# A change to a kernel

A Trainium2 kernel in raw Bass. Each change is traced through the code before it is run; then its result is given, and at the end why.

## The inputs

From the reference program:

~~~python
kernel_name = 'mk_cond_resid_d2_seqx_r8_168db9'
~~~

The reference program's inputs, by name, type and shape:

~~~text
x: float32 [16, 128, 128]
fside_Bx8_0: float32 [16, 8]
condB_sharedgateprob: float32 [16]
itok_B_0_8: int32 [16]
L0_cond_Wg: float32 [8, 128, 512]
L0_cond_Wu: float32 [8, 128, 512]
L0_cond_Wd: float32 [8, 512, 128]
L0_cond_Sg: float32 [128, 512]
L0_cond_Su: float32 [128, 512]
L0_cond_Sd: float32 [512, 128]
L1_cond_W1: float32 [10, 128, 32]
L1_cond_b1: float32 [10, 32]
L1_cond_W2: float32 [10, 32, 128]
L1_cond_b2: float32 [10, 128]
L1_cond_gamma: float32 [10, 128]
L1_cond_beta: float32 [10, 128]
~~~

## The kernel

This version passes the check below. Parts that the changes do not touch are left out, as marked.

~~~python
from contextlib import ExitStack
import concourse.bass as bass
from concourse import mybir
P = 128
B, S, D = 16, 128, 128
NE, F = 9, 512
CHUNKS = F // P
TILES = 4
BATCHES = B // TILES
N = BATCHES * S
A = 32
TALL = 64
STACK = 3 * A + 2
BLOCK = 32
BLOCKS = P // BLOCK
PAIRS = BATCHES // 2
LANGS = 10
LAG = 3
END_LAG = 6
LN_EPS = 1e-5
STATS = 9
WARM_UP = 8
GATES = B * NE
W_COLS = 3 * F
HIDDEN_SLOTS = 3
W_SLOTS = 6
GX_SLOTS = 8
GX_EARLY = 18
HALF = N // 2
SPLIT = 4
W_SCALE = 64.0
X_SCALE = 8.0
H_SCALE = 32.0
HIDDEN_RESCALE = H_SCALE / (W_SCALE * X_SCALE)
OUT_RESCALE = 1.0 / (W_SCALE * H_SCALE)
F32 = mybir.dt.float32
F16 = mybir.dt.float16
I32 = mybir.dt.int32
ALU = mybir.AluOpType
ACT = mybir.ActivationFunctionType
GROUPS = [(t, e) for e in range(NE) for t in (0, 1)] + [(2, e) for e in range(NE)] + [(3, e) for e in range(NE)]
WHOLE = [(t, e, f, 0, N) for t, e in GROUPS[:len(GROUPS) - SPLIT] for f in range(CHUNKS)]
HALVES = [(TILES - 1, e, f, at, HALF) for at in (0, HALF) for e in range(NE - SPLIT, NE) for f in range(CHUNKS)]
STEPS = WHOLE + HALVES
LAST = len(STEPS) - 1
def group_of(n):
    return GROUPS.index(STEPS[n][:2])
def down_at(n):
    return n + LAG + min(max(n - len(WHOLE) - len(HALVES) // 2, 0), END_LAG - LAG)
DOWN_OF = {down_at(n): n for n in range(LAST + 1)}
def last_step(t, at):
    return max(n for n, s in enumerate(STEPS) if s[0] == t and s[3] <= at < s[3] + s[4])
def down_step(t, at):
    return down_at(last_step(t, at))
JOBS = [(0, 0, BATCHES, down_step(0, 0) + 1), (1, 0, BATCHES, down_step(0, 0) + 21),
        (2, 0, BATCHES, down_step(2, 0) + 1), (TILES - 1, 0, BATCHES // 2, down_step(TILES - 1, 0) + 1)]
TAIL = (TILES - 1, BATCHES // 2, BATCHES // 2)
LATE_OUT = (len(JOBS) - 1, JOBS[-1][2] - 1)
MOVED = len(JOBS) - 1
def in_at(j):
    return 1 if j < MOVED else 2
def back_at(j):
    return 6
def stats_at(j):
    return back_at(j) + (2 if j < MOVED else 1)
BEFORE = [sum(job[2] for job in JOBS[:j]) for j in range(len(JOBS) + 1)]
GX_AT = {}
for g in range(2, len(GROUPS)):
    for q in range(BATCHES):
        ahead = max(g - GX_EARLY, 0) * BATCHES + q if g >= GX_EARLY else 0
        at = CHUNKS * (GX_EARLY - 1) - 1 + ahead * 3 // 4 if g >= GX_EARLY else CHUNKS * (g - 1) - 1 + q
        if g == 2:
            at = CHUNKS + min(q, 2)
        GX_AT.setdefault(at, []).append((g, q))
FIRST_W = [(0, HALF), (F, F + HALF), (HALF, F), (F + HALF, 2 * F), (2 * F, W_COLS)]
W_AT = {2 * CHUNKS * e + s: (e + 1, third) for e in range(NE - 1)
        for third, s in enumerate((4, 6, 8) if e == 0 else (2, 4, 6))}
def hi_count(e, third):
    return len(FIRST_W) - 1 + 3 * (e - 1) + third + 1
def lo_count(e, third):
    return len(FIRST_W) + 3 * (e - 1) + third + 1
X_AFTER = {1: 3, 2: lo_count(2, 2), 3: lo_count(3, 2)}
def build(nc, xT, weights, gates, language, w1, w2b2, b1, affine, out):
    with ExitStack() as ctx:
        def sb(name, shape, dt):
            return ctx.enter_context(nc.sbuf_tensor(name, shape, dt))
        def bank(name):
            return ctx.enter_context(nc.psum_tensor(name, [P, N], F32))
        def sem(name):
            return ctx.enter_context(nc.semaphore(name))
        x_full = sb("x_full", [P, TILES * N], F32)
        x_hi = sb("x_hi", [P, TILES * N], F16)
        x_lo = sb("x_lo", [P, TILES * N], F16)
        gx_hi = sb("gx_hi", [P, GX_SLOTS * N], F16)
        gx_lo = sb("gx_lo", [P, GX_SLOTS * N], F16)
        w_full = sb("w_full", [P, W_SLOTS * W_COLS], F32)
        w_hi = sb("w_hi", [P, NE * W_COLS], F16)
        w_lo = sb("w_lo", [P, NE * W_COLS], F16)
        warm = sb("warm", [P, F], F16)
        gates_in = sb("gates_in", [P, GATES], F32)
        rest = sb("rest", [P, B], F32)
        coef = sb("coef", [P, NE * B], F32)
        silu = sb("silu", [P, 2 * N], F32)
        hidden = sb("hidden", [P, HIDDEN_SLOTS * N], F32)
        h_hi = sb("h_hi", [P, CHUNKS * N], F16)
        h_lo = sb("h_lo", [P, CHUNKS * N], F16)
        ident = sb("ident", [P, P], F32)
        ids = sb("ids", [1, B], I32)
        w1_sb = sb("w1_sb", [P, BATCHES * A], F32)
        w2b2_sb = sb("w2b2_sb", [P, PAIRS * D], F32)
        b1_sb = sb("b1_sb", [P, 1], F32)
        affine_sb = sb("affine_sb", [P, B * 2 * D], F32)
        x2T = sb("x2T", [P, N], F32)
        x2_blocks = sb("x2_blocks", [P, N], F32)
        adapt_h = sb("adapt_h", [P, PAIRS * S], F32)
        h_full = sb("h_full", [A, N], F32)
        h_stack = sb("h_stack", [STACK, N], F16)
        w2_full = sb("w2_full", [STACK, BATCHES * D], F32)
        w2_stack = sb("w2_stack", [STACK, BATCHES * D], F16)
        x2 = sb("x2", [P, N], F32)
        x2_beta = sb("x2_beta", [P, N], F32)
# ... lines 122 to 127 left out
        minus_half = sb("minus_half", [P, BATCHES], F32)
        gate_ps = [bank("gate_ps0"), bank("gate_ps1")]
        up_ps = [bank("up_ps0"), bank("up_ps1")]
        moe_ps = [bank("moe_ps0"), bank("moe_ps1")]
# ... lines 132 to 136 left out
        tail_in_ps = [adapt_ps, moe_ps[1]]
        tail_x2_ps = [x2_ps, gate_ps[1]]
        tail_y_ps = [gate_ps[0], up_ps[0]]
        first_gates_loaded = sem("first_gates_loaded")
        gates_loaded = sem("gates_loaded")
        ids_loaded = sem("ids_loaded")
        x0_loaded = [sem(f"x0_loaded{half}") for half in range(2)]
        x_loaded = [sem(f"x_loaded{t}") for t in range(1, TILES)]
        w0_loaded = [sem(f"w0_loaded{i}") for i in range(len(FIRST_W))]
# ... lines 146 to 153 left out
        w_first_hi_ready = sem("w_first_hi_ready")
        x_hi_ready = sem("x_hi_ready")
        x_lo_ready = sem("x_lo_ready")
# ... lines 157 to 159 left out
        w_lo_ready = sem("w_lo_ready")
        gx_hi_ready = sem("gx_hi_ready")
        gx_lo_ready = sem("gx_lo_ready")
        gate_done = sem("gate_done")
        up_done = sem("up_done")
        down_done = sem("down_done")
        silu_ready = sem("silu_ready")
        hidden_ready = sem("hidden_ready")
        h_hi_ready = sem("h_hi_ready")
        h_lo_ready = sem("h_lo_ready")
# ... lines 170 to 193 left out
        result_ready = sem("result_ready")
        def cols(tensor, index, width, rows=P):
            return tensor[0:rows, index * width:(index + 1) * width]
        def full_third(e, third):
            return cols(w_full, e % W_SLOTS * 3 + third, F)
        def expert_w(tensor, e, third, f):
            return cols(tensor, (e * 3 + third) * CHUNKS + f, P)
        def adapter_count(t):
            return 16 * BATCHES * (6 * (t + 1) if t < last_tile else 6 * t + 3)
        def fourth(tensor, q):
            return tensor[q * A:(q + 1) * A]
        def stacked(tensor, q, width, rows=TALL):
            low = q % 2 * TALL
            return tensor[low:low + rows, q // 2 * width:(q // 2 + 1) * width]
        def stats_of(q):
            return cols(stats, q, STATS)
        def gx_part(tensor, g, q):
            return cols(tensor, (g % GX_SLOTS) * BATCHES + q, S)
        def moe_bank(t, at):
            return moe_ps[0] if at > 0 else moe_ps[t % 2]
        def h_slot(tensor, n):
            width = STEPS[n][4]
            low = n % (CHUNKS * N // width) * width
            return tensor[:, low:low + width]
        def silu_slot(n):
            return silu[:, n % 2 * N:n % 2 * N + STEPS[n][4]]
        def hidden_slot(n):
            return hidden[:, n % HIDDEN_SLOTS * N:n % HIDDEN_SLOTS * N + STEPS[n][4]]
        gx_order = [(g, q) for g in (0, 1) for q in range(BATCHES)] + [gq for n in sorted(GX_AT) for gq in GX_AT[n]]
        gx_count = {gq: i + 1 for i, gq in enumerate(gx_order)}
        block = ctx.enter_context(nc.Block())
        @block.sync
        def _(sp):
            def load_first(i):
                low, high = FIRST_W[i]
                sp.dma_start(w_full[:, low:high], weights[0, :, low:high]).then_inc(w0_loaded[i], 16)
            load_first(0)
            sp.dma_start(cols(x_full, 0, HALF), xT[0, :, 0:HALF]).then_inc(x0_loaded[0], 16)
            for i in (1, 2, 3):
                load_first(i)
                if i == 1:
                    sp.dma_start(gates_in[:, 2 * B:], gates[:, 2 * B:]).then_inc(gates_loaded, 16)
            sp.dma_start(cols(x_full, 1, N), xT[1]).then_inc(x_loaded[0], 16)
            load_first(4)
            for e in range(1, NE):
                if e >= W_SLOTS:
                    sp.wait_ge(w_lo_ready, lo_count(e - W_SLOTS, 2))
                sp.dma_start(cols(w_full, e % W_SLOTS, W_COLS), weights[e]).then_inc(w_loaded[e - 1], 16)
                if e in (2, 3):
                    sp.dma_start(cols(x_full, e, N), xT[e]).then_inc(x_loaded[e - 1], 16)
            sp.dma_start(ids[:, :], language).then_inc(ids_loaded, 16)
            sp.wait_ge(ids_loaded, 16)
            def load_adapter(t):
                for q in range(BATCHES):
                    lang = sp.value_load(ids[0:1, t * BATCHES + q:t * BATCHES + q + 1], min_val=0, max_val=LANGS - 1)
                    one = bass.ds(lang, 1)
                    sp.dma_start(cols(w1_sb, q, A), w1[one].rearrange("l h a -> (l h) a")).then_inc(adapter_loaded, 16)
                    w2b2_q = w2b2[one].rearrange("l a h -> (l a) h")
                    if t == last_tile:
                        sp.dma_start(stacked(w2b2_sb, q, D, A + 1), w2b2_q).then_inc(adapter_loaded, 16)
                    else:
                        w2_q = cols(w2_full, q, D, STACK)
                        sp.dma_start(w2_q[0:A], w2b2_q[0:A]).then_inc(adapter_loaded, 16)
                        sp.dma_start(w2_q[A:2 * A], w2b2_q[0:A]).then_inc(adapter_loaded, 16)
                        sp.dma_start(w2_q[2 * A:STACK - 1], w2b2_q).then_inc(adapter_loaded, 16)
                        sp.dma_start(w2_q[STACK - 1:STACK], w2b2_q[A:A + 1]).then_inc(adapter_loaded, 16)
                    sp.dma_start(fourth(b1_sb, q)[:, 0:1], b1[one].rearrange("l a o -> (l a) o")).then_inc(adapter_loaded, 16)
            load_adapter(0)
            for b in range(B):
                lang = sp.value_load(ids[0:1, b:b + 1], min_val=0, max_val=LANGS - 1)
                sp.dma_start(cols(affine_sb, b, 2 * D),
                             affine[bass.ds(lang, 1)].to_broadcast([P, 2 * D])).then_inc(affine_loaded, 16)
            def move_blocks(j):
                sp.wait_ge(blocks_ready, j + 1)
                if j > 0:
                    sp.wait_ge(x2_beta_ready, j)
                    sp.wait_ge(y_ready, BEFORE[j])
                for i in range(BLOCKS):
                    for k in range(BLOCKS):
                        to = x2[k * BLOCK:(k + 1) * BLOCK, :].rearrange("p (q h) -> p q h", h=D)
                        of = x2_blocks[i * BLOCK:(i + 1) * BLOCK, :].rearrange("p (q s) -> p q s", s=S)
                        sp.dma_start(to[:, :, i * BLOCK:(i + 1) * BLOCK],
                                     of[:, :, k * BLOCK:(k + 1) * BLOCK]).then_inc(x2_moved, 16)
            for j, (t, first, count, _) in enumerate(JOBS):
                if j < MOVED:
                    move_blocks(j)
                if t < last_tile:
                    sp.wait_ge(back_done, j + 1)
                    load_adapter(t + 1)
                sp.wait_ge(result_ready, BEFORE[j + 1])
                sp.dma_start(out[t, :, first:first + count].rearrange("s b h -> s (b h)"),
                             result[:, t * N + first * S:t * N + (first + count) * S]).then_inc(stored, 16)
            sp.wait_ge(result_ready, B - 1)
            sp.dma_start(out[last_tile, :, BATCHES - 2], cols(result, B - 2, S)).then_inc(stored, 16)
            sp.wait_ge(stored, 16 * (len(JOBS) + 2))
        @block.tensor
        def _(pe):
            def gate(n):
                t, e, f, at, width = STEPS[n]
                hi, lo, psum = expert_w(w_hi, e, 0, f), expert_w(w_lo, e, 0, f), gate_ps[n % 2][:, 0:width]
                x_at = slice(t * N + at, t * N + at + width)
                if f == 0 and t == 0 and e > 0:
                    pe.wait_ge(w_hi_ready, hi_count(e, 0))
                if n == CHUNKS // 2:
                    pe.wait_ge(w_hi_ready, 2)
                if n > 1:
                    pe.wait_ge(silu_ready, n - 1)
                if n == 0:
                    pe.wait_ge(w_first_hi_ready, 1)
                    pe.wait_ge(x_hi_ready, 2)
                nc.tensor.matmul(psum, hi, x_hi[:, x_at], start=True, stop=False)
                if n == 0:
                    pe.wait_ge(x_lo_ready, 2)
                nc.tensor.matmul(psum, hi, x_lo[:, x_at], start=False, stop=False)
                if f == 0 and t == 0 and e > 0:
                    pe.wait_ge(w_lo_ready, lo_count(e, 0))
                if n in (0, CHUNKS // 2):
                    pe.wait_ge(w_lo_ready, 1 if n == 0 else 3)
                nc.tensor.matmul(psum, lo, x_hi[:, x_at], start=False, stop=True).then_inc(gate_done, 1)
            def up(n):
                t, e, f, at, width = STEPS[n]
                g, last_q = group_of(n), (at + width) // S - 1
                hi, lo, psum = expert_w(w_hi, e, 1, f), expert_w(w_lo, e, 1, f), up_ps[n % 2][:, 0:width]
                gx_at = slice(g % GX_SLOTS * N + at, g % GX_SLOTS * N + at + width)
                if f == 0 and t == 0 and e > 0:
                    pe.wait_ge(w_hi_ready, hi_count(e, 1))
                if n in (0, CHUNKS // 2):
                    pe.wait_ge(w_hi_ready, 1 if n == 0 else 3)
                if f == 0:
                    pe.wait_ge(gx_hi_ready, gx_count[g, last_q])
                if n > 1:
                    pe.wait_ge(hidden_ready, n - 1)
                nc.tensor.matmul(psum, hi, gx_hi[:, gx_at], start=True, stop=False)
                if f == 0:
                    pe.wait_ge(gx_lo_ready, gx_count[g, last_q])
                nc.tensor.matmul(psum, hi, gx_lo[:, gx_at], start=False, stop=False)
                if f == 0 and t == 0 and e > 0:
                    pe.wait_ge(w_lo_ready, lo_count(e, 1))
                if n in (0, CHUNKS // 2):
                    pe.wait_ge(w_lo_ready, 2 if n == 0 else 4)
                nc.tensor.matmul(psum, lo, gx_hi[:, gx_at], start=False, stop=True).then_inc(up_done, 1)
            def down(n):
                t, e, f, at, width = STEPS[n]
                hi, lo, psum = expert_w(w_hi, e, 2, f), expert_w(w_lo, e, 2, f), moe_bank(t, at)[:, at:at + width]
                hi_slot, lo_slot = h_slot(h_hi, n), h_slot(h_lo, n)
                if f == 0 and t == 0:
                    pe.wait_ge(w_lo_ready, lo_count(e, 2) if e > 0 else len(FIRST_W))
                if f == 0 and e == 0 and t > 1:
                    pe.wait_ge(x2T_ready, t - 1)
                if f == 0 and at > 0:
                    pe.wait_ge(x2T_ready, 3)
                start = f == 0 and e == (NE - SPLIT if at > 0 else 0)
                stop = e == NE - 1 and f == CHUNKS - 1
                pe.wait_ge(h_hi_ready, n + 1)
                nc.tensor.matmul(psum, hi, hi_slot, start=start, stop=False)
                nc.tensor.matmul(psum, lo, hi_slot, start=False, stop=False)
                pe.wait_ge(h_lo_ready, n + 1)
                nc.tensor.matmul(psum, hi, lo_slot, start=False, stop=stop).then_inc(down_done, 1)
            def adapter_in(j):
                t, first, count, _ = JOBS[j]
                pe.wait_ge(x2T_ready, j + 1)
                pe.wait_ge(adapter_loaded, adapter_count(t))
                if j > 0:
                    pe.wait_ge(y_ready, BEFORE[j])
                for q in range(first, first + count):
                    last = nc.tensor.matmul(fourth(adapt_ps, q)[:, 0:S], cols(w1_sb, q, A), cols(x2T, q, S),
                                            start=True, stop=True, tile_position=(0, q * A))
                last.then_inc(adapt_done, 1)
                if j < MOVED:
                    return
                pe.wait_ge(consts_ready, 1)
                for q in range(first, first + count):
                    last = nc.tensor.transpose(cols(x2_ps, q, S), cols(x2T, q, S), ident[:, :])
                last.then_inc(x2_transposed, 1)
            def adapter_back(j):
                _, first, count, _ = JOBS[j]
                pe.wait_ge(ones_ready, 3)
                if j < MOVED:
                    pe.wait_ge(w2_lower_ready, j + 1)
                    pe.wait_ge(h_others_ready, 2 * (j + 1))
                    for q in range(BATCHES):
                        last = nc.tensor.matmul(cols(x2_ps, q, D), cols(h_stack, q, S, STACK), cols(w2_stack, q, D, STACK),
                                                start=True, stop=True)
                    last.then_inc(back_done, 1)
                    return
                pe.wait_ge(adapt_h_ready, count)
                pe.wait_ge(x2_ready, 1)
                for q in range(first, first + count):
                    last = nc.tensor.matmul(cols(back_ps[q % 2], q // 2, D), stacked(adapt_h, q, S, A + 1),
                                            stacked(w2b2_sb, q, D, A + 1), start=True, stop=True)
                last.then_inc(back_done, 1)
            pe.wait_ge(warm_ready, 1)
            for _ in range(WARM_UP):
                nc.tensor.matmul(moe_ps[0][:, :], warm[:, 0:P], warm[:, :], start=True, stop=True)
            gate(0)
            gate(1)
            for n in range(LAST + 1):
                t, e, f, _, _ = STEPS[n]
                if t > 0 and e == 0 and f == 0:
                    pe.wait_ge(x_rest_ready, t)
                if n > 1:
                    gate(n)
                up(n)
                if n in DOWN_OF:
                    down(DOWN_OF[n])
                for j, (_, _, _, at) in enumerate(JOBS):
                    if n == at + in_at(j):
                        adapter_in(j)
                    if n == at + back_at(j):
                        adapter_back(j)
            for n in range(LAST + 1, LAST + 1 + END_LAG):
                down(DOWN_OF[n])
            _, first, count = TAIL
            tail = list(enumerate(range(first, first + count)))
            pe.wait_ge(y_ready, BEFORE[-1])
            for i, q in tail:
                pe.wait_ge(x2T_ready, len(JOBS) + i + 1)
                nc.tensor.matmul(fourth(tail_in_ps[i], q)[:, 0:S], cols(w1_sb, q, A), cols(x2T, q, S),
                                 start=True, stop=True, tile_position=(0, q * A)).then_inc(adapt_done, 1)
            for i, q in tail:
                nc.tensor.matmul(tail_y_ps[i][:, 0:D], cols(x2T, q, S), ident[:, :], start=True, stop=False,
                                 is_transpose=True)
            for i, q in tail:
                if i == 0:
                    pe.wait_ge(adapt_h_ready, JOBS[-1][2] + 1)
                else:
                    pe.wait_ge(tail_h_ready, 1)
                nc.tensor.matmul(tail_y_ps[i][:, 0:D], stacked(adapt_h, q, S, A + 1), stacked(w2b2_sb, q, D, A + 1),
                                 start=False, stop=True).then_inc(back_done, 1)
            for i, q in tail:
                nc.tensor.matmul(tail_x2_ps[i][:, 0:D], cols(x2T, q, S), ident[:, :], start=True, stop=False,
                                 is_transpose=True)
            for i, q in tail:
                nc.tensor.matmul(tail_x2_ps[i][:, 0:D], adapt_h[A:A + 1, 0:S],
                                 cols(affine_sb[A:A + 1], 2 * (last_tile * BATCHES + q) + 1, D, 1),
                                 start=False, stop=True).then_inc(x2_transposed, 1)
        @block.scalar
        def _(act):
            act.dma_start(gates_in[:, 0:2 * B], gates[:, 0:2 * B]).then_inc(first_gates_loaded, 16)
            nc.scalar.preload_act_table(ACT.Silu)
            act.dma_start(cols(x_full, 1, HALF), xT[0, :, HALF:]).then_inc(x0_loaded[1], 16)
            def gated_x_hi(g, q):
                t, e = GROUPS[g]
                batch = t * BATCHES + q
                if t > 0 and e == 0 and q == 0:
                    act.wait_ge(x_loaded[t - 1], 16)
                nc.scalar.activation(gx_part(gx_hi, g, q), cols(x_full, batch, S), ACT.Copy,
                                     scale=coef[:, e * B + batch:e * B + batch + 1]).then_inc(gx_hi_ready, 1)
            def weight_hi(e, third):
                if third == 0:
                    act.wait_ge(w_loaded[e - 1], 16)
                nc.scalar.activation(cols(w_hi, 3 * e + third, F), full_third(e, third), ACT.Copy,
                                     scale=W_SCALE).then_inc(w_hi_ready, 1)
            def first_weight_hi(i):
                low, high = FIRST_W[i]
                act.wait_ge(w0_loaded[i], 16)
                nc.scalar.activation(w_hi[:, low:high], w_full[:, low:high], ACT.Copy, scale=W_SCALE).then_inc(w_hi_ready, 1)
            def silu_of(n):
                act.wait_ge(gate_done, n + 1)
                if n > 1:
                    act.wait_ge(hidden_ready, n - 1)
                nc.scalar.activation(silu_slot(n), gate_ps[n % 2][:, 0:STEPS[n][4]], ACT.Silu,
                                     scale=1.0 / W_SCALE).then_inc(silu_ready, 1)
            def hidden_hi(n):
                act.wait_ge(hidden_ready, n + 1)
                nc.scalar.activation(h_slot(h_hi, n), hidden_slot(n), ACT.Copy).then_inc(h_hi_ready, 1)
            def adapter_relu(j):
                t, first, count, _ = JOBS[j]
                act.wait_ge(adapt_done, j + 1)
                act.wait_ge(adapter_loaded, adapter_count(t))
                for q in range(first, first + count):
                    if j < MOVED:
                        nc.scalar.activation(cols(h_full, q, S, A), fourth(adapt_ps, q)[:, 0:S], ACT.Relu,
                                             bias=fourth(b1_sb, q)[:, 0:1]).then_inc(h_full_ready, 1)
                    else:
                        nc.scalar.activation(stacked(adapt_h, q, S, A), fourth(adapt_ps, q)[:, 0:S], ACT.Relu,
                                             bias=fourth(b1_sb, q)[:, 0:1]).then_inc(adapt_h_ready, 1)
            def w2_upper(j):
                act.wait_ge(adapter_loaded, adapter_count(JOBS[j][0]))
                if j > 0:
                    act.wait_ge(back_done, j)
                nc.scalar.activation(w2_stack[:, :], w2_full[:, :], ACT.Copy, scale=W_SCALE).then_inc(w2_upper_ready, 1)
            def h_upper(j):
                act.wait_ge(h_full_ready, BEFORE[j + 1])
                nc.scalar.activation(h_stack[0:A, :], h_full[:, :], ACT.Copy, scale=H_SCALE).then_inc(h_upper_ready, 1)
            def copy_x2(j):
                _, first, count, _ = JOBS[j]
                act.wait_ge(x2_transposed, 1)
                act.wait_ge(x2_beta_ready, j)
                act.wait_ge(y_ready, BEFORE[j])
                part = slice(first * S, (first + count) * S)
                nc.scalar.activation(x2[:, part], x2_ps[:, part], ACT.Copy).then_inc(x2_ready, 1)
            for half in range(2):
                act.wait_ge(x0_loaded[half], 16)
                nc.scalar.activation(cols(x_hi, half, HALF), cols(x_full, half, HALF), ACT.Copy).then_inc(x_hi_ready, 1)
            act.wait_ge(first_coef_ready, 1)
            for q in range(BATCHES):
                gated_x_hi(0, q)
            first_weight_hi(1)
            for n in range(LAST + 1):
                if n == 0:
                    first_weight_hi(2)
                silu_of(n)
                if n < 2:
                    first_weight_hi(3 + n)
                if n == 2:
                    gated_x_hi(1, 0)
                    gated_x_hi(1, 1)
                if n > 0:
                    hidden_hi(n - 1)
                if n == 2:
                    gated_x_hi(1, 2)
                    gated_x_hi(1, 3)
                    act.wait_ge(coef_ready, 1)
                for g, q in GX_AT.get(n, ()):
                    gated_x_hi(g, q)
                if n in W_AT:
                    weight_hi(*W_AT[n])
                for j, (_, _, _, at) in enumerate(JOBS):
                    if n == at and j < MOVED:
                        w2_upper(j)
                    if n == at + in_at(j) + 1:
                        adapter_relu(j)
                    if n == at + in_at(j) + 2 and j < MOVED:
                        h_upper(j)
                    if n == at + in_at(j) + 2 and j >= MOVED:
                        copy_x2(j)
            hidden_hi(LAST)
            q = TAIL[1]
            act.wait_ge(adapt_done, len(JOBS) + 1)
            nc.scalar.activation(stacked(adapt_h, q, S, A), fourth(tail_in_ps[0], q)[:, 0:S], ACT.Relu,
                                 bias=fourth(b1_sb, q)[:, 0:1]).then_inc(adapt_h_ready, 1)
            act.wait_ge(result_ready, B)
            act.dma_start(out[last_tile, :, BATCHES - 1], cols(result, B - 1, S)).then_inc(stored, 16)
        @block.vector
        def _(dve):
            def gated_x_lo(g, q):
                t, e = GROUPS[g]
                batch = t * BATCHES + q
                dve.wait_ge(gx_hi_ready, gx_count[g, q])
                nc.vector.scalar_tensor_tensor(out=gx_part(gx_lo, g, q), in0=cols(x_full, batch, S),
                                               scalar=coef[:, e * B + batch:e * B + batch + 1],
                                               in1=gx_part(gx_hi, g, q), op0=ALU.mult,
                                               op1=ALU.subtract).then_inc(gx_lo_ready, 1)
            def weight_lo(e, third):
                dve.wait_ge(w_hi_ready, hi_count(e, third))
                nc.vector.scalar_tensor_tensor(out=cols(w_lo, 3 * e + third, F), in0=full_third(e, third),
                                               scalar=W_SCALE, in1=cols(w_hi, 3 * e + third, F), op0=ALU.mult,
                                               op1=ALU.subtract).then_inc(w_lo_ready, 1)
            def first_weight_lo(i):
                low, high = FIRST_W[i]
                if i == 0:
                    dve.wait_ge(w_first_hi_ready, 1)
                else:
                    dve.wait_ge(w_hi_ready, i)
                nc.vector.scalar_tensor_tensor(out=w_lo[:, low:high], in0=w_full[:, low:high], scalar=W_SCALE,
                                               in1=w_hi[:, low:high], op0=ALU.mult,
                                               op1=ALU.subtract).then_inc(w_lo_ready, 1)
            def first_x_lo(half):
                dve.wait_ge(x_hi_ready, half + 1)
                nc.vector.tensor_tensor(cols(x_lo, half, HALF), cols(x_full, half, HALF), cols(x_hi, half, HALF),
                                        ALU.subtract).then_inc(x_lo_ready, 1)
            def hidden_of(n):
                dve.wait_ge(silu_ready, n + 1)
                if n > 2:
                    dve.wait_ge(h_lo_ready, n - 2)
                dve.wait_ge(up_done, n + 1)
                nc.vector.scalar_tensor_tensor(out=hidden_slot(n), in0=silu_slot(n),
                                               scalar=HIDDEN_RESCALE, in1=up_ps[n % 2][:, 0:STEPS[n][4]], op0=ALU.mult,
                                               op1=ALU.mult).then_inc(hidden_ready, 1)
            def hidden_lo(n):
                dve.wait_ge(h_hi_ready, n + 1)
                nc.vector.tensor_tensor(h_slot(h_lo, n), hidden_slot(n), h_slot(h_hi, n), ALU.subtract).then_inc(h_lo_ready, 1)
            def moe_out(j):
                t, first, count, _ = JOBS[j]
                dve.wait_ge(down_done, last_step(t, first * S) + 1)
                if j > 0:
                    dve.wait_ge(adapt_done, j)
                    dve.wait_ge(blocks_ready, j)
                nc.vector.scalar_tensor_tensor(out=x2T[:, :], in0=moe_ps[t % 2][:, :], scalar=OUT_RESCALE,
                                               in1=cols(x_full, t, N), op0=ALU.mult,
                                               op1=ALU.add).then_inc(x2T_ready, 1)
            def turn_blocks(j):
                dve.wait_ge(x2T_ready, j + 1)
                if j > 0:
                    dve.wait_ge(x2_moved, 16 * BLOCKS * BLOCKS * j)
                nc.vector.transpose(x2_blocks[:, :], x2T[:, :]).then_inc(blocks_ready, 1)
            def w2_lower(j):
                dve.wait_ge(w2_upper_ready, j + 1)
                nc.vector.scalar_tensor_tensor(out=w2_stack[2 * A:STACK - 1, :], in0=w2_full[2 * A:STACK - 1, :], scalar=W_SCALE,
                                               in1=w2_stack[2 * A:STACK - 1, :], op0=ALU.mult,
                                               op1=ALU.subtract).then_inc(w2_lower_ready, 1)
            def h_others(j):
                dve.wait_ge(h_upper_ready, j + 1)
                nc.vector.tensor_scalar(h_stack[2 * A:3 * A, :], h_full[:, :], H_SCALE, None, ALU.mult).then_inc(h_others_ready, 1)
                nc.vector.scalar_tensor_tensor(out=h_stack[A:2 * A, :], in0=h_full[:, :], scalar=H_SCALE, in1=h_stack[0:A, :],
                                               op0=ALU.mult, op1=ALU.subtract).then_inc(h_others_ready, 1)
# ... lines 591 to 608 left out
            def norm_mean(j, i, q):
                dve.wait_ge(stats_ready, BEFORE[j] + i + 1)
                nc.vector.bn_aggr(cols(moments, q, 2), stats_of(q)).then_inc(mean_ready, 1)
            def norm_scaled(t, q, y_q, done):
                dve.wait_ge(mean_ready, done)
                gamma = cols(affine_sb, 2 * (t * BATCHES + q), D)
                nc.vector.scalar_tensor_tensor(out=cols(scaled, q, D), in0=y_q, scalar=moments[:, 2 * q:2 * q + 1], in1=gamma,
                                               op0=ALU.subtract, op1=ALU.mult).then_inc(scaled_ready, 1)
            def norm_result(rstd_done, t, q, done, x2_beta_q):
                dve.wait_ge(rstd_ready, rstd_done)
                dve.wait_ge(scaled_ready, done)
                nc.vector.scalar_tensor_tensor(out=cols(result, t * BATCHES + q, D), in0=cols(scaled, q, D),
                                               scalar=rstd[:, q:q + 1], in1=x2_beta_q,
                                               op0=ALU.mult, op1=ALU.add).then_inc(result_ready, 1)
            def job_part(j, since):
# ... lines 624 to 630 left out
                for i in range(count):
                    if since == stats_at(j) + i:
                        norm_stats(j, i)
                    if since == stats_at(j) + i + 1:
                        norm_mean(j, i, first + i)
                out_at = stats_at(j) + count + (2 if j < MOVED else 0)
                for i in range(count):
                    if since == out_at + i + 1 and (j, i) != LATE_OUT:
                        dve.wait_ge(x2_beta_ready, j + 1)
                        norm_result(j + 1, t, first + i, BEFORE[j] + i + 1, cols(x2_beta, first + i, D))
                    if since == out_at + i and (j, i) != LATE_OUT:
                        dve.wait_ge(affine_loaded, 16 * B)
                        norm_scaled(t, first + i, cols(y, first + i, D), BEFORE[j] + i + 1)
            nc.vector.memset(warm[:, :], 0.0).then_inc(warm_ready, 1)
            dve.wait_ge(w0_loaded[0], 16)
            nc.vector.tensor_scalar(cols(w_hi, 0, HALF), cols(w_full, 0, HALF), W_SCALE, None,
                                    ALU.mult).then_inc(w_first_hi_ready, 1)
            first_weight_lo(0)
            first_x_lo(0)
            first_x_lo(1)
            for q in range(BATCHES):
                gated_x_lo(0, q)
            first_weight_lo(1)
            for n in range(LAST + 1):
                if n == 0:
                    first_weight_lo(2)
                hidden_of(n)
                for j, (_, _, _, at) in enumerate(JOBS):
                    if n == at:
                        moe_out(j)
                if n < 2:
                    first_weight_lo(3 + n)
                if n == 2:
                    for q in range(BATCHES):
                        gated_x_lo(1, q)
                if n > 0:
                    hidden_lo(n - 1)
                for g, q in GX_AT.get(n, ()):
                    gated_x_lo(g, q)
                if n in W_AT:
                    weight_lo(*W_AT[n])
                for j, (_, _, _, at) in enumerate(JOBS):
                    job_part(j, n - at)
            hidden_lo(LAST)
            late_job, late_i = LATE_OUT
            late_t, late_q = JOBS[late_job][0], JOBS[late_job][1] + late_i
            norm_scaled(late_t, late_q, cols(y, late_q, D), BEFORE[-1])
            t, first, count = TAIL
            j = len(JOBS)
            dve.wait_ge(down_done, LAST + 1)
            dve.wait_ge(x2T_ready, j)
            for q in range(first, first + count):
# ... lines 683 to 688 left out
            nc.vector.tensor_scalar(stacked(adapt_h, q, S, A), fourth(tail_in_ps[1], q)[:, 0:S],
                                    fourth(b1_sb, q)[:, 0:1], 0.0, ALU.add, ALU.max).then_inc(tail_h_ready, 1)
            for i in range(count):
                dve.wait_ge(back_done, j + i + 1)
# ... lines 693 to 700 left out
        def _(pool):
            for low in (0, TALL):
                nc.gpsimd.memset(adapt_h[low + A:low + A + 1, :], 1.0).then_inc(ones_ready, 1)
            pool.wait_ge(ones_ready, 2)
            nc.gpsimd.memset(h_stack[3 * A:STACK, :], H_SCALE).then_inc(ones_ready, 1)
            pool.wait_ge(ones_ready, 3)
            pool.wait_ge(first_gates_loaded, 16)
            shared_in = gates_in[:, 0:B]
            nc.gpsimd.tensor_scalar(rest[:, :], shared_in, -X_SCALE, X_SCALE, ALU.mult, ALU.add).then_inc(rest_ready, 1)
            pool.wait_ge(rest_ready, 1)
            nc.gpsimd.tensor_tensor(coef[:, 0:B], gates_in[:, B:2 * B], rest[:, :], ALU.mult).then_inc(first_coef_ready, 1)
            nc.gpsimd.tensor_scalar(coef[:, (NE - 1) * B:], shared_in, X_SCALE, None, ALU.mult)
            pool.wait_ge(gates_loaded, 16)
            nc.gpsimd.tensor_tensor(coef[:, B:(NE - 1) * B].rearrange("p (e b) -> p e b", b=B),
                                    gates_in[:, 2 * B:].rearrange("p (e b) -> p e b", b=B),
                                    rest[:, :].rearrange("p (o b) -> p o b", o=1).to_broadcast([P, NE - 2, B]),
                                    ALU.mult).then_inc(coef_ready, 1)
            for t in range(1, TILES):
                pool.wait_ge(x_loaded[t - 1], 16)
                if t > 1:
                    pool.wait_ge(w_lo_ready, X_AFTER[t])
                nc.gpsimd.tensor_copy(cols(x_hi, t, N), cols(x_full, t, N)).then_inc(x_rest_hi_ready, 1)
                pool.wait_ge(x_rest_hi_ready, t)
                if t == 1:
                    pool.wait_ge(w_lo_ready, X_AFTER[t])
                nc.gpsimd.tensor_tensor(cols(x_lo, t, N), cols(x_full, t, N), cols(x_hi, t, N),
                                        ALU.subtract).then_inc(x_rest_ready, 1)
            nc.gpsimd.memset(ident[:, :], 0.0).then_inc(ident_zeroed, 1)
            nc.gpsimd.memset(minus_half[:, :], -0.5).then_inc(ident_zeroed, 1)
            nc.gpsimd.memset(stats[:, :], 0.0).then_inc(eps_ready, 1)
            pool.wait_ge(eps_ready, 1)
            eps_part = stats[:, :].rearrange("p (q s) -> p q s", s=STATS)[:, :, STATS - 1]
            nc.gpsimd.memset(eps_part, D * LN_EPS).then_inc(eps_ready, 1)
            pool.wait_ge(ident_zeroed, 2)
            nc.gpsimd.affine_select(out=ident[:, :], in_=ident[:, :], compare_op=ALU.not_equal, fill=1.0, base=0,
                                    pattern=[[-1, P]], channel_multiplier=1).then_inc(consts_ready, 1)
            affine_v = affine_sb[:, :].rearrange("p (q two h) -> p q two h", two=2, h=D)
            x2_v = x2[:, :].rearrange("p (q h) -> p q h", h=D)
            x2_beta_v = x2_beta[:, :].rearrange("p (q h) -> p q h", h=D)
            pool.wait_ge(affine_loaded, 16 * B)
            var_eps = moments[:, :].rearrange("p (q two) -> p q two", two=2)[:, :, 1]
            def power(done, part):
                pool.wait_ge(mean_ready, done)
                nc.gpsimd.tensor_tensor(rstd[:, part], var_eps[:, part], minus_half[:, part],
                                        ALU.pow).then_inc(rstd_ready, 1)
            for j, (t, first, count, _) in enumerate(JOBS):
                part = slice(first, first + count)
                if j < MOVED:
                    pool.wait_ge(x2_moved, 16 * BLOCKS * BLOCKS * (j + 1))
                else:
                    pool.wait_ge(x2_ready, 1)
                if j > 0:
                    pool.wait_ge(result_ready, BEFORE[j])
                beta = affine_v[:, t * BATCHES + first:t * BATCHES + first + count, 1]
                nc.gpsimd.tensor_tensor(x2_beta_v[:, part], x2_v[:, part], beta, ALU.add).then_inc(x2_beta_ready, 1)
                power(BEFORE[j + 1], part)
            _, first, count = TAIL
            for i in range(count):
                power(BEFORE[-1] + i + 1, slice(first + i, first + i + 1))
_OUT = "out_dram"
def kernel(**inputs):
# ... lines 762 to 769 left out
    gates = np.concatenate([a["condB_sharedgateprob"].reshape(1, B), a["fside_Bx8_0"].T.reshape(1, -1)], axis=1)
# ... lines 771 to 782 left out
    for name in list(arrays):
        arrays[name] = np.ascontiguousarray(arrays[name])
        args.append(nc.dram_tensor(name, arrays[name].shape, mybir.dt.from_np(arrays[name].dtype),
                                   kind="ExternalInput").ap())
    out = nc.dram_tensor(_OUT, (TILES, S, BATCHES, D), F32, kind="ExternalOutput").ap()
# ... lines 788 to 791 left out
~~~

## The check

Each version is built for the chip and then run in the instruction-level simulator with its race detector on. The run must end, and the outputs must be finite and agree with the reference within bounds. A version can fail by a data race, a semaphore race, a deadlock, NaN or inf, wrong values, a read of memory that it has not written, or a refusal by the build. The simulator fills memory that was never written with NaN and refuses most reads of bytes that still belong to an earlier tile. The race detector takes semaphore waits and drains, with what follows from them, as order. Queue order serves between TensorE's matmuls and transposes, except in the row-tile case below; on another engine it does not order a compute instruction's write after an earlier compute instruction's read, whatever the distance. It also counts as data races, when nothing orders them, two engines on one PSUM bank and 32-partition quadrant, reads included; two matmuls from different row tiles of one tiling mode into one bank and quadrant; and two Pool instructions in which different Q7 cores both read or both write the same 16 partitions, the cores being counted from each operand's start partition. A wait on an engine's compute instruction covers its earlier compute instructions. Most reads of SBUF or PSUM bytes last written under another tensor's name are refused, padding included.

## Change 1, to the kernel above

~~~diff
--- before.py
+++ after.py
@@ -16,13 +16,15 @@
 PAIRS = BATCHES // 2
 LANGS = 10
 LAG = 3
+FIRST_LAG = 5
+H_SLOTS = 6
 END_LAG = 6
 LN_EPS = 1e-5
 STATS = 9
 WARM_UP = 8
 GATES = B * NE
 W_COLS = 3 * F
-HIDDEN_SLOTS = 3
+HIDDEN_SLOTS = 4
 W_SLOTS = 6
 GX_SLOTS = 8
 GX_EARLY = 18
@@ -46,8 +48,11 @@
 def group_of(n):
     return GROUPS.index(STEPS[n][:2])
 def down_at(n):
-    return n + LAG + min(max(n - len(WHOLE) - len(HALVES) // 2, 0), END_LAG - LAG)
-DOWN_OF = {down_at(n): n for n in range(LAST + 1)}
+    first = max(FIRST_LAG - LAG - max(n - 2 * CHUNKS + 1, 0), 0)
+    return n + LAG + first + min(max(n - len(WHOLE) - len(HALVES) // 2, 0), END_LAG - LAG)
+DOWN_OF = {}
+for n in range(LAST + 1):
+    DOWN_OF.setdefault(down_at(n), []).append(n)
 def last_step(t, at):
     return max(n for n, s in enumerate(STEPS) if s[0] == t and s[3] <= at < s[3] + s[4])
 def down_step(t, at):
@@ -72,6 +77,8 @@
         if g == 2:
             at = CHUNKS + min(q, 2)
         GX_AT.setdefault(at, []).append((g, q))
+HIDDEN_PARTS_AT = {n + 1: [n] for n in range(5, LAST)}
+HIDDEN_PARTS_AT.update({3: [0], 4: [1, 2], 5: [3, 4]})
 FIRST_W = [(0, HALF), (F, F + HALF), (HALF, F), (F + HALF, 2 * F), (2 * F, W_COLS)]
 W_AT = {2 * CHUNKS * e + s: (e + 1, third) for e in range(NE - 1)
         for third, s in enumerate((4, 6, 8) if e == 0 else (2, 4, 6))}
@@ -102,8 +109,8 @@
         coef = sb("coef", [P, NE * B], F32)
         silu = sb("silu", [P, 2 * N], F32)
         hidden = sb("hidden", [P, HIDDEN_SLOTS * N], F32)
-        h_hi = sb("h_hi", [P, CHUNKS * N], F16)
-        h_lo = sb("h_lo", [P, CHUNKS * N], F16)
+        h_hi = sb("h_hi", [P, H_SLOTS * N], F16)
+        h_lo = sb("h_lo", [P, H_SLOTS * N], F16)
         ident = sb("ident", [P, P], F32)
         ids = sb("ids", [1, B], I32)
         w1_sb = sb("w1_sb", [P, BATCHES * A], F32)
@@ -213,7 +220,7 @@
             return moe_ps[0] if at > 0 else moe_ps[t % 2]
         def h_slot(tensor, n):
             width = STEPS[n][4]
-            low = n % (CHUNKS * N // width) * width
+            low = n % (H_SLOTS * N // width) * width
             return tensor[:, low:low + width]
         def silu_slot(n):
             return silu[:, n % 2 * N:n % 2 * N + STEPS[n][4]]
@@ -227,14 +234,13 @@
             def load_first(i):
                 low, high = FIRST_W[i]
                 sp.dma_start(w_full[:, low:high], weights[0, :, low:high]).then_inc(w0_loaded[i], 16)
-            load_first(0)
-            sp.dma_start(cols(x_full, 0, HALF), xT[0, :, 0:HALF]).then_inc(x0_loaded[0], 16)
+            for half in range(2):
+                sp.dma_start(cols(x_full, half, HALF), xT[0, :, half * HALF:(half + 1) * HALF]).then_inc(x0_loaded[half], 16)
             for i in (1, 2, 3):
                 load_first(i)
-                if i == 1:
-                    sp.dma_start(gates_in[:, 2 * B:], gates[:, 2 * B:]).then_inc(gates_loaded, 16)
             sp.dma_start(cols(x_full, 1, N), xT[1]).then_inc(x_loaded[0], 16)
             load_first(4)
+            sp.dma_start(gates_in[:, 2 * B:], gates[:, 2 * B:]).then_inc(gates_loaded, 16)
             for e in range(1, NE):
                 if e >= W_SLOTS:
                     sp.wait_ge(w_lo_ready, lo_count(e - W_SLOTS, 2))
@@ -296,20 +302,30 @@
                     pe.wait_ge(w_hi_ready, hi_count(e, 0))
                 if n == CHUNKS // 2:
                     pe.wait_ge(w_hi_ready, 2)
-                if n > 1:
-                    pe.wait_ge(silu_ready, n - 1)
-                if n == 0:
-                    pe.wait_ge(w_first_hi_ready, 1)
-                    pe.wait_ge(x_hi_ready, 2)
+                pe.wait_ge(silu_ready, n - 1)
                 nc.tensor.matmul(psum, hi, x_hi[:, x_at], start=True, stop=False)
-                if n == 0:
-                    pe.wait_ge(x_lo_ready, 2)
                 nc.tensor.matmul(psum, hi, x_lo[:, x_at], start=False, stop=False)
                 if f == 0 and t == 0 and e > 0:
                     pe.wait_ge(w_lo_ready, lo_count(e, 0))
-                if n in (0, CHUNKS // 2):
-                    pe.wait_ge(w_lo_ready, 1 if n == 0 else 3)
+                if n == CHUNKS // 2:
+                    pe.wait_ge(w_lo_ready, 3)
                 nc.tensor.matmul(psum, lo, x_hi[:, x_at], start=False, stop=True).then_inc(gate_done, 1)
+            def first_gates():
+                pe.wait_ge(w_first_hi_ready, 1)
+                for half in range(2):
+                    x_at = slice(half * HALF, (half + 1) * HALF)
+                    pe.wait_ge(x_hi_ready, half + 1)
+                    for n in range(2):
+                        nc.tensor.matmul(gate_ps[n][:, x_at], expert_w(w_hi, 0, 0, n), x_hi[:, x_at], start=True, stop=False)
+                    pe.wait_ge(x_lo_ready, half + 1)
+                    for n in range(2):
+                        nc.tensor.matmul(gate_ps[n][:, x_at], expert_w(w_hi, 0, 0, n), x_lo[:, x_at], start=False, stop=False)
+                    pe.wait_ge(w_lo_ready, 1)
+                    for n in range(2):
+                        last = nc.tensor.matmul(gate_ps[n][:, x_at], expert_w(w_lo, 0, 0, n), x_hi[:, x_at], start=False,
+                                                stop=True)
+                        if half == 1:
+                            last.then_inc(gate_done, 1)
             def up(n):
                 t, e, f, at, width = STEPS[n]
                 g, last_q = group_of(n), (at + width) // S - 1
@@ -385,8 +401,7 @@
             pe.wait_ge(warm_ready, 1)
             for _ in range(WARM_UP):
                 nc.tensor.matmul(moe_ps[0][:, :], warm[:, 0:P], warm[:, :], start=True, stop=True)
-            gate(0)
-            gate(1)
+            first_gates()
             for n in range(LAST + 1):
                 t, e, f, _, _ = STEPS[n]
                 if t > 0 and e == 0 and f == 0:
@@ -394,15 +409,15 @@
                 if n > 1:
                     gate(n)
                 up(n)
-                if n in DOWN_OF:
-                    down(DOWN_OF[n])
+                for m in DOWN_OF.get(n, ()):
+                    down(m)
                 for j, (_, _, _, at) in enumerate(JOBS):
                     if n == at + in_at(j):
                         adapter_in(j)
                     if n == at + back_at(j):
                         adapter_back(j)
             for n in range(LAST + 1, LAST + 1 + END_LAG):
-                down(DOWN_OF[n])
+                down(*DOWN_OF[n])
             _, first, count = TAIL
             tail = list(enumerate(range(first, first + count)))
             pe.wait_ge(y_ready, BEFORE[-1])
@@ -429,9 +444,10 @@
                                  start=False, stop=True).then_inc(x2_transposed, 1)
         @block.scalar
         def _(act):
+            low, high = FIRST_W[0]
+            act.dma_start(w_full[:, low:high], weights[0, :, low:high]).then_inc(w0_loaded[0], 16)
+            nc.scalar.preload_act_table(ACT.Silu)
             act.dma_start(gates_in[:, 0:2 * B], gates[:, 0:2 * B]).then_inc(first_gates_loaded, 16)
-            nc.scalar.preload_act_table(ACT.Silu)
-            act.dma_start(cols(x_full, 1, HALF), xT[0, :, HALF:]).then_inc(x0_loaded[1], 16)
             def gated_x_hi(g, q):
                 t, e = GROUPS[g]
                 batch = t * BATCHES + q
@@ -486,25 +502,22 @@
             for half in range(2):
                 act.wait_ge(x0_loaded[half], 16)
                 nc.scalar.activation(cols(x_hi, half, HALF), cols(x_full, half, HALF), ACT.Copy).then_inc(x_hi_ready, 1)
+            first_weight_hi(1)
             act.wait_ge(first_coef_ready, 1)
             for q in range(BATCHES):
                 gated_x_hi(0, q)
-            first_weight_hi(1)
             for n in range(LAST + 1):
-                if n == 0:
-                    first_weight_hi(2)
                 silu_of(n)
                 if n < 2:
-                    first_weight_hi(3 + n)
-                if n == 2:
-                    gated_x_hi(1, 0)
-                    gated_x_hi(1, 1)
-                if n > 0:
-                    hidden_hi(n - 1)
-                if n == 2:
-                    gated_x_hi(1, 2)
-                    gated_x_hi(1, 3)
+                    first_weight_hi(2 + n)
+                if n in (1, 2):
+                    for q in (0, 1):
+                        gated_x_hi(1, 2 * (n - 1) + q)
+                if n == 3:
+                    first_weight_hi(4)
                     act.wait_ge(coef_ready, 1)
+                for m in HIDDEN_PARTS_AT.get(n, ()):
+                    hidden_hi(m)
                 for g, q in GX_AT.get(n, ()):
                     gated_x_hi(g, q)
                 if n in W_AT:
@@ -645,8 +658,8 @@
             dve.wait_ge(w0_loaded[0], 16)
             nc.vector.tensor_scalar(cols(w_hi, 0, HALF), cols(w_full, 0, HALF), W_SCALE, None,
                                     ALU.mult).then_inc(w_first_hi_ready, 1)
+            first_x_lo(0)
             first_weight_lo(0)
-            first_x_lo(0)
             first_x_lo(1)
             for q in range(BATCHES):
                 gated_x_lo(0, q)
@@ -658,13 +671,15 @@
                 for j, (_, _, _, at) in enumerate(JOBS):
                     if n == at:
                         moe_out(j)
-                if n < 2:
-                    first_weight_lo(3 + n)
+                if n == 0:
+                    first_weight_lo(3)
                 if n == 2:
                     for q in range(BATCHES):
                         gated_x_lo(1, q)
-                if n > 0:
-                    hidden_lo(n - 1)
+                if n == 3:
+                    first_weight_lo(4)
+                for m in HIDDEN_PARTS_AT.get(n, ()):
+                    hidden_lo(m)
                 for g, q in GX_AT.get(n, ()):
                     gated_x_lo(g, q)
                 if n in W_AT:
~~~

### Trace

1. Hunks in order.
 - Constants: `FIRST_LAG = 5`, `H_SLOTS = 6`, `HIDDEN_SLOTS` 3 to 4.
 - `down_at` gains an early lag; `DOWN_OF` becomes a dict of lists.
 - `HIDDEN_PARTS_AT` is new: {3:[0], 4:[1,2], 5:[3,4], 6:[5], ...}.
 - `h_hi`, `h_lo` and `h_slot` go to six whole slots.
 - SP loads both x halves and moves the `gates_in` tail DMA; ACT now loads `FIRST_W[0]`.
 - `gate` loses its n = 0 and n = 1 branches; `first_gates` does both steps by halves in `gate_ps[0]` and `gate_ps[1]`.
 - The PE loop walks lists of downs.
 - ACT moves `first_weight_hi`, `gated_x_hi(1, ..)`, the `coef_ready` wait and `hidden_hi`.
 - DVE swaps `first_x_lo(0)` with `first_weight_lo(0)`, moves `first_weight_lo(4)`, and takes `hidden_lo` from the table.

2. Space. The printed SBUF tensors after the change come to about 185.6 KB per partition. The growth is 2048 (`hidden`) + 2 x 2048 (`h_hi`, `h_lo`) = 6144 bytes. Some allocations lie in left-out lines, so the total cannot be formed. Nothing printed exceeds the roughly 208 KiB that the Trainium skill's SBUF page gives as usable.

3. Down schedule. For n = 0..7 the lag is 5, so downs fall at 5..12. n = 8 has lag 4 and lands at 12; n = 9 has lag 3 and lands at 12; n = 10 lands at 13. `DOWN_OF[12]` is therefore [7, 8, 9], in rising order. At the end, n = 147 has lag 6 and lands at 153, and n = 154..159 land at 160..165, one each, so `down(*DOWN_OF[n])` unpacks a single item. The JOBS steps depend only on later n, where the formula is unchanged.

4. Can `hidden_hi(n)` overwrite an h slot that PE still reads? Six slots put n on the slot of n-6. With lag 5, down(n-6) is issued at n-1, before up(n). `hidden_hi(n)` waits for `hidden_ready` n+1, behind `up_done` n+1, and the skill's TensorE page says matmuls complete in program order. At the change to halves, n = 128 takes column 8 x 256 = 2048, whole slot 4, last used by n = 124, whose down is at 127. n = 132 takes slot 0, last used by n = 126, whose down is at 129. Both precede.

5. `first_gates`. Does the second `start=True` in a bank spoil the first half? For each n the half 0 group runs hi, hi x lo, lo and is complete before half 1 starts. The skill's PSUM page says `first_mm` clears bits and not data, so finished sums in columns 0..255 stay. The two n use separate banks. `gate_done` rises only with half 1: 1 for n = 0, 2 for n = 1, matching `act.wait_ge(gate_done, n + 1)`.

6. Inputs of `first_gates`. `w_hi` columns 0..255 come from DVE under `w_first_hi_ready`; `x_hi` and `x_lo` halves are counted 1 and 2; `w_lo` by `w_lo_ready` 1. DVE's order `first_x_lo(0)`, `first_weight_lo(0)`, `first_x_lo(1)` waits only on ACT's x conversions, which wait only on DMAs, and on `w_first_hi_ready`, which DVE itself raises before them. No cycle there.

7. Weight counts. ACT's `w_hi_ready`: 1 before the loop, 2 after silu(0), 3 after silu(1), 4 at n = 3. DVE's `first_weight_lo(2)` before `hidden_of(0)` needs 2; ACT gets there with `gate_done` 1, which needs only `w_lo_ready` 1. `first_weight_lo(3)` after `hidden_of(0)` needs 3, reached after silu(1) with `gate_done` 2. PE at n = 2 needs `w_hi_ready` 2 and 3 and `w_lo_ready` 3 and 4: all met.

8. Group 1 gating. ACT issues q = 0, 1 at n = 1 and q = 2, 3 at n = 2, agreeing with `gx_count` 5..8. DVE consumes them at n = 2. Group 2 first needs `coef` beyond column B at n = 4, after the wait at n = 3. The Pool chain for `coef_ready` needs `gates_loaded`, whose SP DMA still comes before any SP wait.

9. Hidden parts against the waits that stayed. `hidden_of` is not in any hunk and still reads
 `if n > 2: dve.wait_ge(h_lo_ready, n - 2)`.
 `h_lo_ready` is incremented in the printed code only by `hidden_lo`, on DVE itself. Question: is `hidden_lo(0)` issued before `hidden_of(3)`?
 DVE by trip:
 - n = 0: lo(2), `hidden_of(0)`, lo(3); the table has no entry.
 - n = 1: `hidden_of(1)`; no entry.
 - n = 2: `hidden_of(2)` (no h_lo wait, since 2 is not > 2), four `gated_x_lo(1, q)`; no entry.
 - n = 3: `hidden_of(3)` first waits for `silu_ready` 4, then `h_lo_ready` >= 1. At this point no `hidden_lo` has been issued; `hidden_lo(0)` stands later in the same trip, at `for m in HIDDEN_PARTS_AT.get(n, ())`.
 The old loop issued `hidden_lo(0)` at n = 1, which is why the wait held there. Now `h_lo_ready` is 0 and the queue that must raise it is blocked by the wait. Even past it, n = 4 would ask for 2 with only `hidden_lo(0)` issued.

10. Could another engine release it? PE only waits on `h_lo_ready` in `down`, and ACT and Pool have no line for it. The left-out `job_part` lines cannot help before this point: `job_part(j, n - at)` runs for jobs whose `at` is far beyond 3. DVE therefore stops at its n = 3 trip. PE then stops at up(5), which needs `hidden_ready` 4, and ACT at silu(5), which needs the same.

11. Does a race come first? Before DVE's n = 3 the new accesses are `first_gates` and the moved DMAs, closed in steps 5 to 8. `gate(2)` reuses `gate_ps[0]` after `silu_ready` 1. Up to `hidden_of(2)` the hidden slots are 0, 1, 2, all fresh.

12. Weighing: the wait of step 9 cannot be met on any schedule, and nothing earlier was found to race. The forecast is a deadlock on the Vector queue at `hidden_of(3)`, with the tensor and scalar queues stalling behind it.

Verdict before the run: it deadlocks (chance of passing: 2 in 100).

### Result

The version deadlocked.

~~~text
DeadlockException: Deadlock detected!
simulate(): machine quiescent with 17 timeline(s) still parked — deadlock:
  Core 0: DVE waits for an instruction of its own.
  Core 0: DVE is stuck at I-4225 (EventSemaphore, just before kernel.py:574): h_lo_ready (Sem143) is 0 and must be >= 1. DVE I-4230 (TensorTensor, kernel.py:579) would add 1, but comes 3 instructions after this wait, on the same 
~~~

## Trying a fix

Step 9 found this: DVE's I-4225 is the wait in `hidden_of(3)`, with `h_lo_ready` 0 against 1, and I-4230 is `hidden_lo(0)`, later on that queue. With `HIDDEN_SLOTS = 4`, the repair can make step n wait only for `hidden_lo(n - 4)`. The message is cut.

~~~diff
--- before.py
+++ after.py
@@ -569,6 +569,6 @@
             def hidden_of(n):
                 dve.wait_ge(silu_ready, n + 1)
-                if n > 2:
-                    dve.wait_ge(h_lo_ready, n - 2)
+                if n >= HIDDEN_SLOTS:
+                    dve.wait_ge(h_lo_ready, n - HIDDEN_SLOTS + 1)
                 dve.wait_ge(up_done, n + 1)
                 nc.vector.scalar_tensor_tensor(out=hidden_slot(n), in0=silu_slot(n),
~~~

`hidden_of(3)` takes a fresh slot. Steps 4, 5 and 6 need counts 1, 2 and 3, against 1, 3 and 5 already issued; later steps have n - 1. `hidden_lo(n - 4)` waits for `hidden_hi(n - 4)`, so both readers of a reused slot are covered. Space is unchanged. The six h slots stay behind `up_done`, as step 4 found. The remaining risk is a fault beyond trip 3 in parts left out, so a pass is likely. Chance of passing: 90 in 100.

The patched version passed the check.

The run confirms that the new wait ends the deadlock and that the whole version builds, finishes and agrees with the reference; the patched version was not run on a chip. It cures the fault: for n from 4, the wait counts `hidden_lo(n - 4)`, the last user of the slot. No part of the change is given up, and no second printed place needs mending. No hunk was proven alone.

## Why change 1 failed

A queue cannot pass a wait that needs an increment standing behind it on that same queue. This follows from the code, and the Trainium skill's PSUM page calls VectorE's queue strict FIFO, so a chip would hang too (not run). Before the change, `if n > 0: hidden_lo(n - 1)` issued the first release on trip 1, two trips before the wait asked for it.

The trace in hindsight. Step 9 decided it, and it holds: the trip-by-trip list of DVE's calls shows the release behind the wait. Step 10's stalls at up(5) and silu(5) also follow, both needing `hidden_ready` 4 with 3 reached. Step 2 left the space total open because of unprinted tensors. The patched version passed with only the wait altered, which settles for the simulator the space question and the closures of `first_gates`, the h slots and the weight counts.

To carry over. When a change alters the number of buffer slots or delays the instruction that frees them, recompute every reuse wait from the slot count. Then list that engine's calls for the first trips, to see that each increment it must itself issue precedes its wait.
